# A change to a kernel

A Trainium2 kernel in Tile. Each change is traced through the code before it is run; then its result is given, and at the end why.

## The inputs

The reference program's inputs, by name, type and shape:

~~~text
x: float32 [128, 64, 512]
itok_B_1_198: int32 [128]
L0_cond_weights: float32 [200, 64, 64]
L0_ffn_W1: float32 [2048, 512]
L0_ffn_b1: float32 [2048]
L0_ffn_W2: float32 [512, 2048]
L0_ffn_b2: float32 [512]
~~~

## The kernel

This version passes the check below. Parts that the changes do not touch are left out, as marked.

~~~python
from contextlib import ExitStack
import concourse.bass as bass
import concourse.tile as tile
from concourse import bass_isa, mybir
from concourse._compat import with_exitstack
from concourse.masks import make_identity
F32 = mybir.dt.float32
BF16 = mybir.dt.bfloat16
F32R = mybir.dt.float32r
F8 = mybir.dt.float8e4
I8 = mybir.dt.int8
I32 = mybir.dt.int32
AF = mybir.ActivationFunctionType
ALU = mybir.AluOpType
AX = mybir.AxisListType
PSUM = bass.MemoryType.PSUM
P = 128
THRESHOLD = 0.05
QMAX = 7.0
EPS = 1e-8
class InOrder:
    def __init__(self, tc, engine):
        self._tc, self._engine = tc, engine
    def __getattr__(self, name):
        make = getattr(self._engine, name)
        return lambda *args, **kw: self._tc.keep_in_program_order(make(*args, **kw))
# ... lines 27 to 38 left out
):
    nc = tc.nc
    pe, act, dve, pool, sp = (
        InOrder(tc, e) for e in (nc.tensor, nc.scalar, nc.vector, nc.gpsimd, nc.sync)
    )
    B, C, T = x.shape
    S, _, D = weights.shape
    H = W1.shape[0]
    assert 2 * C == P and 2 * D == P and W1.shape[1] == T and C == D
    NT = T // P
    NH = H // P
    PAIRS = 4
    BLK = PAIRS * P
    NB = B // (2 * PAIRS)
    NG = 4
    GH = NH // NG
    WCH = GH * T
    LAG = 2
    SEVEN = range(2, 13)
    HALF = BLK // 2
    const = ctx.enter_context(tc.tile_pool(name="const", bufs=1))
    big = ctx.enter_context(tc.tile_pool(name="big", bufs=20))
    gather = ctx.enter_context(tc.tile_pool(name="gather", bufs=PAIRS))
    half = ctx.enter_context(tc.tile_pool(name="half", bufs=10))
    ps_c = ctx.enter_context(tc.tile_pool(name="ps_c", bufs=2, space=PSUM))
    ps_h = ctx.enter_context(tc.tile_pool(name="ps_h", bufs=2, space=PSUM))
    ps_y = ctx.enter_context(tc.tile_pool(name="ps_y", bufs=1, space=PSUM))
    x_blk = x.rearrange("(n j p) c t -> n (p c) j t", j=PAIRS, p=2)
    out_blk = out.rearrange("(n j p) c t -> n (p c) j t", j=PAIRS, p=2)
    def pair_of_pairs(h):
        return slice(h * PAIRS // 2, (h + 1) * PAIRS // 2)
    def load_x(n):
        xt = big.tile([P, PAIRS, T], F32, tag="big", name=f"xt_{n}")
        for h in range(2):
            js = pair_of_pairs(h)
            sp.dma_start(out=xt[:, js, :], in_=x_blk[n][:, js, :])
        return [xt[:, pair_of_pairs(h), :] for h in range(2)]
    def half_x(n, h):
        xt = half.tile([P, PAIRS // 2, T], F32, tag="half", name=f"xt_{n}_{h}")
        sp.dma_start(out=xt, in_=x_blk[n][:, pair_of_pairs(h), :])
        return xt
    def split_x(n):
        return [half_x(n, h) for h in range(2)]
    first = big.tile([P, 5, max(B, P)], F32, tag="big", name="first")
    cond_i = first[:, 0, :B].bitcast(I32)
    sp.dma_start(out=cond_i, in_=conditions.partition_broadcast(P))
    nat1, nat2 = [], []
    PIECES = [[slice(0, GH)], [slice(0, GH)], [slice(0, 2), slice(2, GH)]]
    PIECES.append([slice(0, 2), slice(2, 3), slice(3, GH)])
    for g in range(NG):
        w = big.tile([P, GH, T], F32, tag="big", name=f"nat1_{g}")
        rows1 = W1[g * GH * P : (g + 1) * GH * P, :].rearrange("(k p) t -> p k t", p=P)
        for ks in PIECES[g]:
            sp.dma_start(out=w[:, ks, :], in_=rows1[:, ks, :])
        nat1.append(w)
    x_next = load_x(0)
    b1n = first[:NH, 4, :P]
    sp.dma_start(out=b1n, in_=b1.rearrange("(k p) -> k p", p=P))
    for g in range(NG):
        w = big.tile([P, NT, GH * P], F32, tag="big", name=f"nat2_{g}")
        sp.dma_start(
            out=w,
            in_=W2[:, g * GH * P : (g + 1) * GH * P].rearrange("(i p) h -> p i h", p=P),
        )
        nat2.append(w)
    b2b = const.tile([P, T], F32)
    sp.dma_start(out=b2b, in_=b2.partition_broadcast(P))
    ident_b = const.tile([P, P], BF16)
    make_identity(nc, ident_b)
    ident_f = const.tile([P, P], F32)
    make_identity(nc, ident_f)
    ones_b = const.tile([P, P], BF16)
    pool.memset(ones_b, 1.0)
    ones_f = const.tile([P, P], F32)
    pool.memset(ones_f, 1.0)
    chan = const.tile([P, 1], I32)
    for h in range(2):
        pool.iota(chan[h * C : (h + 1) * C, :], pattern=[[0, 1]], base=0, channel_multiplier=1)
    chan_f = const.tile([P, 1], F32)
    dve.tensor_copy(chan_f, chan)
    rows = const.tile([P, B // 2], I32)
    cond_f = first[:, 1, :B]
    dve.tensor_copy(cond_f, cond_i)
    wrap = first[:, 2, :B]
    dve.tensor_scalar(wrap, cond_f, 0.0, float(S), ALU.is_lt, ALU.mult)
    dve.tensor_tensor(cond_f, cond_f, wrap, ALU.add)
    dve.tensor_scalar(cond_f, cond_f, 0.0, float(S - 1), ALU.max, ALU.min)
    cond_2 = cond_f.rearrange("p (j two) -> p j two", two=2)
    def half_of(h):
        return slice(h * C, (h + 1) * C)
    for h in range(2):
        dve.tensor_scalar(
            rows[half_of(h), :],
            cond_2[half_of(h), :, h],
            float(C),
            chan_f[half_of(h), :],
            ALU.mult,
            ALU.add,
        )
    table = weights.rearrange("s c d -> (s c) d")
    diag = const.tile([P, PAIRS, P], F32)
    pool.memset(diag, 0.0)
    def fetch(n, j):
        pair = n * PAIRS + j
        wg = gather.tile([P, D], F32, tag="wg", name=f"wg_{pair}")
        pool.indirect_dma_start(
            out=wg[:, :],
            out_offset=None,
            in_=table,
            in_offset=bass.IndirectOffsetOnAxis(ap=rows[:, pair : pair + 1], axis=0),
        )
        return wg
    def place(j, wg):
        for h in range(2):
            pool.tensor_copy(diag[half_of(h), j, h * D : (h + 1) * D], wg[half_of(h), :])
    def parts(n):
        return [big.tile([P, NT, BLK], F32R, tag="big", name=f"x{k}_{n}") for k in range(2)]
    def split(src, hi, lo, engine=dve):
        act.copy(hi, src)
        engine.tensor_tensor(lo, src, hi, ALU.subtract)
    def pair_of(xt, j):
        return xt[j // 2][:, j % 2, :]
    def mix(xp, j, pc):
        for c in range(NT):
            pe.matmul(
                out=pc[:, c, :],
                lhsT=xp[:, c * P : (c + 1) * P],
                rhs=diag[:, j, :],
                start=True,
                stop=True,
            )
    def condition(n, j, xp, two):
        pc = ps_c.tile([P, NT, P], F32, tag="pc", name=f"pc_{n}_{j}")
        mix(xp, j, pc)
        split(pc, *(t[:, :, j * P : (j + 1) * P] for t in two))
    w1t = big.tile([P, NH, NT, P], F8, tag="big", name="w1t")
    w1t_f = w1t.rearrange("p h c k -> p h (c k)")
    w2t = big.tile([P, NH, T], F8, tag="big", name="w2t")
    def spread(top1, out, wide_top):
        dve.tensor_copy(wide_top, top1.to_broadcast([P, P]))
        tops = ps_c.tile([P, P], F32, tag="pc", name=f"tops_{out.name}")
        pe.transpose(tops, wide_top, ident_f)
        return tops
    def thresholds(w, top, room):
        top1 = const.tile([P, 1], F32, name=f"top1_{w}")
        dve.tensor_reduce(top1, top, AX.X, ALU.max)
        delta = const.tile([P, 1], F32, name=f"delta_{w}")
        tops = spread(top1, delta, room)
        yield
        dve.tensor_reduce(delta, tops, AX.X, ALU.max)
        dve.tensor_scalar(delta, delta, THRESHOLD, None, ALU.mult)
        minus = const.tile([P, 1], F32, name=f"minus_{w}")
        dve.tensor_scalar(minus, delta, -1.0, None, ALU.mult)
        yield delta, minus
    def alpha_of(w, sums, count):
        dve.tensor_scalar(count, count, 1.0, None, ALU.max)
        dve.reciprocal(count, count)
        alpha = const.tile([P, 1], F32, name=f"alpha_{w}")
        dve.tensor_tensor(alpha, sums, count, ALU.mult)
        return alpha
    def turn(dst, src, name):
        pt = ps_c.tile([P, len(src), NT, P], BF16, tag="pc", name=f"pt_{name}")
        for i, tiles in enumerate(src):
            for c, t in enumerate(tiles):
                pe.transpose(pt[:, i, c, :], t, ident_b)
        return lambda engine, dst=dst, i=slice(0, len(src)): (
            engine.copy(dst, pt[:, i], saturate=False)
            if engine is act
            else engine.tensor_copy(dst, pt[:, i], saturate=False)
        )
    def turn1(g, i, sign):
        hc = g * GH + 2 * i
        return turn(
            w1t[:, hc : hc + 2],
            [
                [sign[:, (2 * i + k) * T + c * P :][:, :P] for c in range(NT)]
                for k in range(2)
            ],
            f"1_{g}_{i}",
        )
    def turn2(g, i, sign):
        hc = g * GH + 2 * i
        return turn(
            w2t[:, hc : hc + 2].rearrange("p k (c d) -> p k c d", c=NT),
            [
                [sign[:, c * GH * P + (2 * i + k) * P :][:, :P] for c in range(NT)]
                for k in range(2)
            ],
            f"2_{g}_{i}",
        )
    def flat(w):
        return w.rearrange("p a b -> p (a b)")
    signs = [big.tile([P, 2, WCH], BF16, tag="big", name=f"signs_{i}") for i in range(2)]
    junk = big.tile([P, 2, WCH], BF16, tag="big", name="junk")
    above, above_last = junk[:, 0, :], junk[:, 1, :]
    top_1 = const.tile([P, sum(map(len, PIECES))], F32)
    sums1 = const.tile([P, NG], F32)
    def sign1(g):
        act.activation(signs[g // 2][:, g % 2, :], flat(nat1[g]), AF.Sign)
    def abs1(g):
        if g == NG - 1:
            mags.append(big.tile([P, GH, T], F32, tag="big", name="mag"))
        else:
            mags.append(nat1[g])
        act.activation(flat(mags[g]), flat(nat1[g]), AF.Abs)
    mags = []
    idle = ps_h.tile([P, T], F32, tag="ph", name="idle")
    pool.memset(above[:, :T], 1.0)
    for _ in range(52):
        pe.matmul(out=idle, lhsT=ones_b, rhs=above[:, :T], start=True, stop=True)
    at = 0
    for g in range(NG):
        for ks in PIECES[g]:
            dve.tensor_reduce(
                top_1[:, at : at + 1],
# ... lines 254 to 259 left out
        if g < NG - 1:
            sign1(g)
            abs1(g)
    fetched = [fetch(0, j) for j in range(PAIRS)]
    for j in range(PAIRS):
        place(j, fetched[j])
    fetched = [fetch(1, j) for j in range(PAIRS)]
    two_next = parts(0)
    pcs = []
    def mix0(j):
        pc = ps_y.tile([P, NT, P], F32, tag=f"py{j}", name=f"pc_0_{j}")
        mix(pair_of(x_next, j), j, pc)
        pcs.append(pc)
    def hi0(j):
        act.copy(two_next[0][:, :, j * P : (j + 1) * P], pcs[j])
    def lo0(j):
        part = slice(j * P, (j + 1) * P)
        dve.tensor_tensor(
            two_next[1][:, :, part], pcs[j], two_next[0][:, :, part], ALU.subtract
        )
    find = thresholds("w1", top_1, first[:, 3, :P])
    next(find)
    delta1, minus1 = next(find)
    mix0(0)
    mix0(1)
    hi0(0)
    hi0(1)
    tern1 = {}
    def mask1(g, part=slice(0, WCH)):
        if g not in tern1:
            tern1[g] = big.tile([P, 2, WCH], BF16, tag="big", name=f"tern1_{g}")
        dve.tensor_scalar(
            tern1[g][:, 0, part], flat(mags[g])[:, part], delta1, None, ALU.is_gt
        )
    def signed1(g, part=slice(0, WCH)):
        both = tern1[g]
        dve.tensor_tensor(
            both[:, 1, part], both[:, 0, part], signs[g // 2][:, g % 2, part], ALU.mult
        )
    def count1(g, number, first, final):
        for i in range(WCH // T):
            pe.matmul(
                out=number,
                lhsT=ones_b,
                rhs=tern1[g][:, 0, i * T : (i + 1) * T],
                start=(first and i == 0),
                stop=(final and i == WCH // T - 1),
            )
    def above1(g):
        act.activation(
            above, flat(mags[g]), AF.Relu, bias=minus1, accum_out=sums1[:, g : g + 1]
        )
    parts1 = slice(0, WCH // 2), slice(WCH // 2, WCH)
    mask1(0, parts1[0])
    signed1(0, parts1[0])
    turned = turn1(0, 0, tern1[0][:, 1, :])
    lo0(0)
    lo0(1)
    mix0(2)
    mix0(3)
    pb = ps_c.tile([P, NH], F32, tag="pc", name="pb")
    pe.transpose(pb, b1n, ident_f[:NH, :NH])
    b1t = const.tile([P, NH], F32)
    wf1 = [half.tile([P, 2, NT, P], F32R, tag="half", name=f"wf1_{i}") for i in range(2)]
    w1f = [wf1[i // 2][:, i % 2] for i in range(4)]
    turned(act, w1f[0], 0)
    hi0(2)
    hi0(3)
    turned(act)
    sign1(3)
    lo0(2)
    lo0(3)
    mask1(0, parts1[1])
    signed1(0, parts1[1])
    dve.tensor_copy(b1t, pb)
    cond = {0: two_next}
    hidden = {}
    wide1 = {(0, 0): w1f[0]}
# ... lines 338 to 340 left out
    ymax = const.tile([P, NB + 1, PAIRS], F32)
    alpha = {}
    def widen1(n, hc):
        w = w1f[hc % 4] if n == 0 else w1f[hc % 2]
        pool.tensor_copy(w, w1t[:, hc])
        wide1[n, hc] = w
    def widen2(n, hc):
        if n == 0 and hc < NH - LAG:
            w = w2f[hc % 4]
        elif n == NB - 1 and hc == NH - 1:
            w = flat(w1f[0])
        else:
            w = w2f[hc % 2]
        pool.tensor_copy(w, w2t[:, hc])
        wide2[n, hc] = w
    def layer1(n, hc, ph, pieces=1):
        w = wide1.pop((n, hc))
        for i in range(pieces):
            part = slice(i * BLK // pieces, (i + 1) * BLK // pieces)
            for c in range(NT):
                for k in range(2):
                    pe.matmul(
                        out=ph[:, part],
                        lhsT=w[:, c, :],
                        rhs=cond[n][k][:, c, part],
                        start=(c == 0 and k == 0),
                        stop=(c == NT - 1 and k == 1),
                    )
    def bend(n, hc, ph, two, hf, engine=dve):
        act.activation(hf, ph, AF.Gelu, bias=b1t[:, hc : hc + 1], scale=alpha[1])
        if engine is None:
            act.copy(two[0], hf)
            open_low[n, hc] = lambda: dve.tensor_tensor(two[1], hf, two[0], ALU.subtract)
        else:
            split(hf, *two, engine)
        hidden[n, hc] = two
    open_low = {}
    def low(n, hc):
        open_low.pop((n, hc), lambda: None)()
    def layer2(n, hc, js=range(PAIRS)):
        two = hidden[n, hc]
        w = wide2[n, hc]
        if n not in ypsum:
            ypsum[n] = [
                ps_y.tile([P, T], F32, tag=f"py{j}", name=f"py{j}_{n}") for j in range(PAIRS)
            ]
        for j in js:
            for k in range(2):
                pe.matmul(
                    out=ypsum[n][j],
                    lhsT=two[k][:, j * P : (j + 1) * P],
                    rhs=w,
                    start=(hc == 0 and k == 0),
                    stop=(hc == NH - 1 and k == 1),
                )
    def result(n, j):
        if j == 0:
            ys.append(big.tile([P, PAIRS, T], F32, tag="big", name=f"y{n}"))
        dve.scalar_tensor_tensor(
            ys[n][:, j, :], ypsum[n][j], alpha[2], b2b, ALU.mult, ALU.add
        )
    def largest(n, j):
        dve.tensor_reduce(
            ymax[:, n, j : j + 1], ys[n][:, j, :], AX.X, ALU.max, apply_absolute_value=True
        )
    waiting = {}
    pairs0 = {}
    rings = [half.tile([P, 2, BLK], F32, tag="half", name=f"ring_{i}") for i in range(2)]
    ring = [rings[i // 2][:, i % 2, :] for i in range(4)]
    def early(hc):
        slot = (hc + 1) % 5
        if slot < 2:
            ph = ps_h.tile([P, BLK], F32, tag="ph", name=f"ph_0_{hc}")
        else:
            ph = ps_y.tile([P, BLK], F32, tag=f"py{slot - 2}", name=f"ph_0_{hc}")
        layer1(0, hc, ph, 2 if hc == 0 else 1)
        waiting[hc] = ph
    def early_bend(hc):
        if hc % 2 == 0:
            pairs0[hc // 2] = big.tile([P, 2, 2, BLK], F32R, tag="big", name=f"h_{hc}")
        h = pairs0[hc // 2]
        bend(
            0,
            hc,
            waiting.pop(hc),
            [h[:, hc % 2, k, :] for k in range(2)],
            ring[hc % 4],
            pool if hc in (0, 2, 4, 6, 8, 12, 14) else dve,
        )
    def alpha_1():
        total = ps_c.tile([P, NG], F32, tag="pc", name="total1")
        pe.matmul(out=total, lhsT=ones_f, rhs=sums1, start=True, stop=True)
        count = const.tile([P, 1], F32, name="count1")
        dve.tensor_reduce(count, number, AX.X, ALU.add)
        count_last = const.tile([P, 1], F32, name="count1_last")
        dve.tensor_reduce(count_last, number_last, AX.X, ALU.add)
        kept = const.tile([P, 1], F32, name="kept1")
        dve.tensor_reduce(kept, total, AX.X, ALU.add)
        dve.scalar_tensor_tensor(kept, count, delta1, kept, ALU.mult, ALU.add)
        dve.tensor_tensor(count, count, count_last, ALU.add)
        alpha[1] = alpha_of("w1", kept, count)
    top_2 = const.tile([P, NG], F32)
    delta = []
    signs2 = {}
    sums2 = const.tile([P, 2, NG], F32)
    def largest2(g):
        dve.tensor_reduce(
            top_2[:, g : g + 1], flat(nat2[g]), AX.X, ALU.max, apply_absolute_value=True
        )
    def signed2(g):
        delta2, minus2 = delta
        both = big.tile([P, 2, WCH], BF16, tag="big", name=f"tern2_{g}")
        signs2[g] = both
        dve.tensor_scalar(both[:, 0, :], flat(nat2[g]), minus2, None, ALU.is_lt)
        yield
        dve.scalar_tensor_tensor(
            both[:, 1, :], flat(nat2[g]), delta2, both[:, 0, :], ALU.is_gt, ALU.subtract
        )
        yield
    def sum2(g):
        both = signs2[g]
        act.activation(
            both[:, 0, :], both[:, 1, :], AF.Square, accum_out=sums2[:, 1, g : g + 1]
        )
        dve.tensor_tensor_reduce(
            out=flat(nat2[g]),
            in0=flat(nat2[g]),
            in1=both[:, 1, :],
            scale=1.0,
            scalar=0.0,
            op0=ALU.mult,
            op1=ALU.add,
            accum_out=sums2[:, 0, g : g + 1],
        )
    def alpha_2():
        total = ps_c.tile([P, 2, NG], F32, tag="pc", name="total2")
        pe.matmul(
            out=total.rearrange("p a g -> p (a g)"),
            lhsT=ones_f,
            rhs=sums2.rearrange("p a g -> p (a g)"),
            start=True,
            stop=True,
        )
        both = const.tile([P, 2], F32, name="both2")
        dve.tensor_reduce(both, total, AX.X, ALU.add)
        alpha[2] = alpha_of("w2", both[:, 0:1], both[:, 1:2])
    widen1(0, 1)
    early(0)
    mask1(1)
    turned = turn1(0, 1, tern1[0][:, 1, :])
    turned(act)
    widen1(0, 2)
    number = ps_y.tile([P, T], F32, tag="py3", name="number")
    count1(0, number, True, False)
    signed1(1)
    abs1(3)
    mask1(2)
    above1(0)
    above1(1)
    early(1)
    turned = turn1(1, 0, tern1[1][:, 1, :])
    count1(1, number, False, False)
    widen1(0, 3)
    mask1(3)
    turned(act)
    above1(2)
    early(2)
    widen1(0, 4)
    dve.tensor_tensor_reduce(
        out=above_last,
        in0=flat(mags[3]),
        in1=tern1[3][:, 0, :],
        scale=1.0,
        scalar=0.0,
        op0=ALU.mult,
        op1=ALU.add,
        accum_out=sums1[:, 3:4],
    )
    turned = turn1(1, 1, tern1[1][:, 1, :])
    count1(2, number, False, True)
    number_last = ps_c.tile([P, T], F32, tag="pc", name="number_last")
    count1(3, number_last, True, True)
    early(3)
    turned(dve)
    widen1(0, 5)
    for j in range(PAIRS):
        place(j, fetched[j])
    alpha_1()
    signed1(2)
    early(4)
    largest2(0)
    early_bend(0)
    x_next = load_x(1)
    two_next = parts(1)
    wf2 = [half.tile([P, 2, T], F32R, tag="half", name=f"wf2_{i}") for i in range(2)]
    w2f = [wf2[i // 2][:, i % 2, :] for i in range(4)]
    find = thresholds("w2", top_2, above.bitcast(F32)[:, :P])
    made = {}
    puts = {}
    def put(key):
        puts.pop(key)(act)
    def ahead(hc):
        if hc in (6, 7):
            puts[hc] = turn1(2, hc - 6, tern1[2][:, 1, :])
        if hc in (10, 11):
            puts[hc] = turn1(3, hc - 10, tern1[3][:, 1, :])
        if hc == 14:
            puts["2a"] = turn2(0, 0, signs2[0][:, 1, :])
        if hc == 15:
            puts["2b"] = turn2(0, 1, signs2[0][:, 1, :])
    def behind(hc):
        if hc in (6, 8, 10, 11):
            put({8: 7}.get(hc, hc))
        if hc in (5, 6, 8):
            largest2({5: 1, 6: 2, 8: 3}[hc])
        if hc == 7:
            signed1(3)
        if hc == 10:
            next(find)
            delta.extend(next(find))
            made[0] = signed2(0)
            next(made[0])
        if hc == 11:
            next(made[0])
        if hc == 14:
            put("2a")
        if hc == 15:
            widen2(0, 0)
    for hc in range(5, NH):
        ahead(hc)
        early(hc)
        if hc + 1 < NH:
            widen1(0, hc + 1)
        early_bend(hc - 4)
        behind(hc)
    widen2(0, 1)
    made[1] = signed2(1)
    next(made[1])
    early_bend(NH - 4)
    early_bend(NH - 3)
    put("2b")
    next(made[1])
    early_bend(NH - 2)
    early_bend(NH - 1)
    for hc in range(NH - LAG):
        if hc + 2 < NH - LAG:
            widen2(0, hc + 2)
        layer2(0, hc)
        g, i = divmod(hc, GH)
        if g + 1 < NG and i in (1, 2):
            turn2(g + 1, i - 1, signs2[g + 1][:, 1, :])(act)
        if g + 2 < NG:
            if i == 0:
                made[g + 2] = signed2(g + 2)
            if i in (0, 2):
                next(made[g + 2])
        if hc in (1, 3, 5, 7):
            condition(1, hc // 2, pair_of(x_next, hc // 2), two_next)
        if 8 <= hc < 8 + NG:
            sum2(hc - 8)
    cond[1] = two_next
    x_next, two_next, fetched = [], [], []
    hf = ring
    widen1(1, 0)
    widen2(0, NH - LAG)
    w1p = w1t_f.rearrange("p (k two) m -> p k two m", two=2)
    a11, a12 = w1p[:, :, 0, : 2 * P], w1p[:, :, 0, 2 * P :]
    a21, a22 = w1p[:, :, 1, : 2 * P], w1p[:, :, 1, 2 * P :]
    extra = {}
    def combine():
        w1s = big.tile([P, NH // 2, 4, 2 * P], F8, tag="big", name="w1s")
        extra["w1s"] = w1s
        s1, s2, s4, s3 = (w1s[:, :, i, :] for i in range(4))
        for out, in0, in1, op in (
            (s1, a21, a22, ALU.add),
            (s2, s1, a11, ALU.subtract),
            (s4, a12, s2, ALU.subtract),
            (s3, a11, a21, ALU.subtract),
        ):
            dve.tensor_tensor(out, in0, in1, op, saturate=False)
            yield
    def groups(k):
        w1s = extra["w1s"]
        return (
            ((0, 0, T, w1t_f[:, 2 * k]),),
            ((1, 0, T // 2, w1s[:, k, 0]), (1, T // 2, T, w1t_f[:, 2 * k + 1, T // 2 :])),
            ((2, 0, T, flat(w1s[:, k, 1:3])),),
            ((3, 0, T // 2, w1s[:, k, 3]),),
        )
    def widen7(k, g):
        for i, lo, hi, src in groups(k)[g]:
            pool.tensor_copy(flat(w1f[i])[:, lo:hi], src)
    def parts7(n):
        return (
            big.tile([P, 2, NT, HALF], F32R, tag="big", name=f"xb_{n}"),
            [big.tile([P, 4, 2, HALF], F32R, tag="big", name=f"xt{k}_{n}") for k in range(2)],
            half.tile([P, 2, 2, HALF], F32R, tag="half", name=f"xl_{n}"),
        )
    def condition7(n, j, xp, two):
        xb, xts, xl = two
        cols = slice(j * C, (j + 1) * C)
        pc = ps_c.tile([P, NT, P], F32, tag="pc", name=f"pc_{n}_{j}")
# ... lines 643 to 657 left out
    def quarter_x(n, j):
        sp.dma_start(out=extra["x"][:, j % 2, :], in_=x_blk[n][:, j, :])
    def product(out, w, b, first):
        for c in range(2):
            for k in range(2):
                pe.matmul(
                    out=out,
                    lhsT=w[:, c, :],
                    rhs=b[k][:, c, :],
                    start=(first and c == 0 and k == 0),
                    stop=(c == 1 and k == 1),
                    skip_group_check=True,
                )
    def seven(n, k, behind, second):
# ... lines 672 to 679 left out
        def tokens(t):
            return t.rearrange("p (j h d) -> p h j d", j=PAIRS, h=2)
        def turned(t):
            return t.rearrange("p (j d) -> p j d", j=PAIRS)
        def bend7(i, h):
            two = half.tile([P, 2, BLK], F32R, tag="half", name=f"h_{n}_{2 * k + i}")
            bend(n, 2 * k + i, h, [two[:, q, :] for q in range(2)], h, None)
# ... lines 687 to 715 left out
        behind(5)
        return lambda: bend7(1, hb)
    steps = [(n, hc) for n in range(NB) for hc in range(NH)]
    again = []
    dying = [flat(t).bitcast(F32).rearrange("p (j t) -> p j t", j=PAIRS) for t in (w1t_f, w2t)]
    def lend(t, n, hc):
        if n == NB - 1 and hc % (NH // PAIRS) == NH // PAIRS - 1:
            j = hc // (NH // PAIRS)
            sp.dma_start(out=dying[t][:, j, :], in_=x_blk[3 + t][:, j, :])
    def eight(s):
        n, hc = steps[s]
# ... lines 727 to 736 left out
        if n + 1 < NB:
            if hc == 0:
                if n + 1 == SEVEN[0]:
                    extra["x"] = half.tile([P, 2, T], F32, tag="half", name="x_quarters")
# ... lines 741 to 753 left out
        ph = ps_h.tile([P, BLK], F32, tag="ph", name=f"ph_{n}_{hc}")
        layer1(n, hc, ph)
        two = half.tile([P, 2, BLK], F32R, tag="half", name=f"h_{n}_{hc}")
# ... lines 757 to 784 left out
    def pair(n, k, finish):
# ... lines 786 to 788 left out
        before = steps[s - 2], steps[s - 1]
        def second(i):
            layer2(*before[i // PAIRS], [i % PAIRS])
        def results(js):
            if before[1][1] == NH - 1:
                for j in js:
                    result(n - 1, j)
        def behind(i):
            if i == 0:
                finish()
                widen2(*before[1])
                if k == 0:
                    two_next.append(parts7(n + 1) if n + 1 in SEVEN else parts(n + 1))
            if i == 1:
                low(*before[1])
                if leaves:
                    widen1(n + 1, 0)
                else:
                    widen7(ahead, 1)
                    widen7(ahead, 0)
                if k < PAIRS:
                    fetched.append(fetch(n + 1, k))
                if 2 <= k < 2 + PAIRS:
                    place(k - 2, fetched[PAIRS * (n - 1) + k - 2])
            if i == 2:
                if parting:
                    parting.pop()()
                if k == 1:
                    quarter_x(n + 1, 0)
                    quarter_x(n + 1, 1)
                if k in (4, 5):
                    quarter_x(n + 1, k - 2)
                widen2(*steps[s])
                if not leaves:
                    widen7(ahead, 2)
            if i == 3:
                results(range(2))
            if i == 4:
                if not leaves:
                    widen7(ahead, 3)
                if 3 <= k < 3 + PAIRS:
                    xp = extra["x"][:, (k - 3) % 2, :]
                    if n + 1 in SEVEN:
                        parting.append(condition7(n + 1, k - 3, xp, two_next[-1]))
                    else:
                        condition(n + 1, k - 3, xp, two_next[-1])
                    cond[n + 1] = two_next[-1]
                if k in (1, 2):
                    for j in (2 * k - 2, 2 * k - 1):
                        largest(n - 1, j)
            if i == 5:
                results(range(2, PAIRS))
# ... lines 841 to 844 left out
    while s < len(steps):
        n, hc = steps[s]
        if n in SEVEN:
            if s == SEVEN[0] * NH:
                extra["xy"] = [ps_h.tile([P, BLK], F32, tag="ph", name=f"xy_{i}") for i in range(2)]
                extra["z"] = ps_c.tile([P, BLK], F32, tag="pc", name="z")
# ... lines 851 to 863 left out
    for _ in range(2):
# ... lines 865 to 869 left out
        for hc in range(NH - 1 - LAG, NH):
# ... lines 871 to 876 left out
    ymax1 = const.tile([P, 1], F32)
# ... lines 878 to 880 left out
    scale = const.tile([P, 1], F32, name="scale")
# ... lines 882 to 884 left out
    inverse = const.tile([P, 1], F32)
# ... lines 886 to 888 left out
    AHEAD = len(xs)
# ... lines 890 to 909 left out
_INS = [
# ... lines 911 to 918 left out
def kernel(**inputs):
    import numpy as np
    import concourse.bacc as bacc
    from concourse.bass_utils import run_bass_kernel_spmd
    nc = bacc.Bacc("TRN2", target_bir_lowering=False, num_devices=1)
    arrays, args = {}, []
    for name in _INS:
        a = np.ascontiguousarray(inputs[name])
        arrays[f"in_{name}"] = a
        args.append(
            nc.dram_tensor(
                f"in_{name}", a.shape, mybir.dt.from_np(a.dtype), kind="ExternalInput"
            ).ap()
        )
    shape = inputs["x"].shape
    args.append(nc.dram_tensor("out_0", shape, F32, kind="ExternalOutput").ap())
    with tile.TileContext(nc) as tc:
        tile_cond_ternary_ffn(tc, *args)
    r = run_bass_kernel_spmd(nc, [arrays], core_ids=[0])
    return r.results[0]["out_0"]
~~~

## The check

Each version is built for the chip and then run in the instruction-level simulator with its race detector on. The run must end, and the outputs must be finite and agree with the reference within bounds. A version can fail by a data race, a semaphore race, a deadlock, NaN or inf, wrong values, a read of memory that it has not written, or a refusal by the build. The simulator fills memory that was never written with NaN and refuses most reads of bytes that still belong to an earlier tile. Tile gives a tile its slot at its first write; tiles of one tag take their slots in the order in which the code first writes them, while other ready work may be reordered; a deadlock over slots is found when the kernel is built.

## Change 1, to the kernel above

~~~diff
--- before.py
+++ after.py
@@ -43,10 +43,9 @@
     )
     B, C, T = x.shape
     S, _, D = weights.shape
-    H = W1.shape[0]
-    assert 2 * C == P and 2 * D == P and W1.shape[1] == T and C == D
     NT = T // P
-    NH = H // P
+    NH = W1.shape[1]
+    assert 2 * C == P and 2 * D == P and C == D and W1.shape == (P, NH, NT, P)
     PAIRS = 4
     BLK = PAIRS * P
     NB = B // (2 * PAIRS)
@@ -79,62 +78,49 @@
         return xt
     def split_x(n):
         return [half_x(n, h) for h in range(2)]
-    first = big.tile([P, 5, max(B, P)], F32, tag="big", name="first")
-    cond_i = first[:, 0, :B].bitcast(I32)
-    sp.dma_start(out=cond_i, in_=conditions.partition_broadcast(P))
+    first = big.tile([P, 4, P], F32, tag="big", name="first")
+    cond_i, cond_f, wrap = (first[:, i, : B // 2] for i in range(3))
+    cond_i = cond_i.bitcast(I32)
+    act.dma_start(out=cond_i, in_=conditions)
     nat1, nat2 = [], []
     PIECES = [[slice(0, GH)], [slice(0, GH)], [slice(0, 2), slice(2, GH)]]
     PIECES.append([slice(0, 2), slice(2, 3), slice(3, GH)])
+    W1f = W1.rearrange("p k c h -> p k (c h)")
     for g in range(NG):
         w = big.tile([P, GH, T], F32, tag="big", name=f"nat1_{g}")
-        rows1 = W1[g * GH * P : (g + 1) * GH * P, :].rearrange("(k p) t -> p k t", p=P)
         for ks in PIECES[g]:
-            sp.dma_start(out=w[:, ks, :], in_=rows1[:, ks, :])
+            sp.dma_start(out=w[:, ks, :], in_=W1f[:, g * GH :, :][:, ks, :])
         nat1.append(w)
     x_next = load_x(0)
-    b1n = first[:NH, 4, :P]
-    sp.dma_start(out=b1n, in_=b1.rearrange("(k p) -> k p", p=P))
+    b1t = const.tile([P, NH], F32)
+    sp.dma_start(out=b1t, in_=b1)
     for g in range(NG):
-        w = big.tile([P, NT, GH * P], F32, tag="big", name=f"nat2_{g}")
-        sp.dma_start(
-            out=w,
-            in_=W2[:, g * GH * P : (g + 1) * GH * P].rearrange("(i p) h -> p i h", p=P),
-        )
+        w = big.tile([P, GH, T], F32, tag="big", name=f"nat2_{g}")
+        sp.dma_start(out=w, in_=W2[:, g * GH : (g + 1) * GH, :])
         nat2.append(w)
     b2b = const.tile([P, T], F32)
     sp.dma_start(out=b2b, in_=b2.partition_broadcast(P))
-    ident_b = const.tile([P, P], BF16)
-    make_identity(nc, ident_b)
+    ones_b = const.tile([P, P], BF16)
+    pool.memset(ones_b, 1.0)
     ident_f = const.tile([P, P], F32)
     make_identity(nc, ident_f)
-    ones_b = const.tile([P, P], BF16)
-    pool.memset(ones_b, 1.0)
     ones_f = const.tile([P, P], F32)
     pool.memset(ones_f, 1.0)
+    unused = const.tile([P, 1], F32)
+    act.activation(unused, ones_f[:, :1], AF.Gelu)
     chan = const.tile([P, 1], I32)
     for h in range(2):
         pool.iota(chan[h * C : (h + 1) * C, :], pattern=[[0, 1]], base=0, channel_multiplier=1)
     chan_f = const.tile([P, 1], F32)
     dve.tensor_copy(chan_f, chan)
     rows = const.tile([P, B // 2], I32)
-    cond_f = first[:, 1, :B]
     dve.tensor_copy(cond_f, cond_i)
-    wrap = first[:, 2, :B]
     dve.tensor_scalar(wrap, cond_f, 0.0, float(S), ALU.is_lt, ALU.mult)
     dve.tensor_tensor(cond_f, cond_f, wrap, ALU.add)
     dve.tensor_scalar(cond_f, cond_f, 0.0, float(S - 1), ALU.max, ALU.min)
-    cond_2 = cond_f.rearrange("p (j two) -> p j two", two=2)
+    dve.tensor_scalar(rows, cond_f, float(C), chan_f, ALU.mult, ALU.add)
     def half_of(h):
         return slice(h * C, (h + 1) * C)
-    for h in range(2):
-        dve.tensor_scalar(
-            rows[half_of(h), :],
-            cond_2[half_of(h), :, h],
-            float(C),
-            chan_f[half_of(h), :],
-            ALU.mult,
-            ALU.add,
-        )
     table = weights.rearrange("s c d -> (s c) d")
     diag = const.tile([P, PAIRS, P], F32)
     pool.memset(diag, 0.0)
@@ -171,9 +157,6 @@
         pc = ps_c.tile([P, NT, P], F32, tag="pc", name=f"pc_{n}_{j}")
         mix(xp, j, pc)
         split(pc, *(t[:, :, j * P : (j + 1) * P] for t in two))
-    w1t = big.tile([P, NH, NT, P], F8, tag="big", name="w1t")
-    w1t_f = w1t.rearrange("p h c k -> p h (c k)")
-    w2t = big.tile([P, NH, T], F8, tag="big", name="w2t")
     def spread(top1, out, wide_top):
         dve.tensor_copy(wide_top, top1.to_broadcast([P, P]))
         tops = ps_c.tile([P, P], F32, tag="pc", name=f"tops_{out.name}")
@@ -196,45 +179,19 @@
         alpha = const.tile([P, 1], F32, name=f"alpha_{w}")
         dve.tensor_tensor(alpha, sums, count, ALU.mult)
         return alpha
-    def turn(dst, src, name):
-        pt = ps_c.tile([P, len(src), NT, P], BF16, tag="pc", name=f"pt_{name}")
-        for i, tiles in enumerate(src):
-            for c, t in enumerate(tiles):
-                pe.transpose(pt[:, i, c, :], t, ident_b)
-        return lambda engine, dst=dst, i=slice(0, len(src)): (
-            engine.copy(dst, pt[:, i], saturate=False)
-            if engine is act
-            else engine.tensor_copy(dst, pt[:, i], saturate=False)
-        )
-    def turn1(g, i, sign):
-        hc = g * GH + 2 * i
-        return turn(
-            w1t[:, hc : hc + 2],
-            [
-                [sign[:, (2 * i + k) * T + c * P :][:, :P] for c in range(NT)]
-                for k in range(2)
-            ],
-            f"1_{g}_{i}",
-        )
-    def turn2(g, i, sign):
-        hc = g * GH + 2 * i
-        return turn(
-            w2t[:, hc : hc + 2].rearrange("p k (c d) -> p k c d", c=NT),
-            [
-                [sign[:, c * GH * P + (2 * i + k) * P :][:, :P] for c in range(NT)]
-                for k in range(2)
-            ],
-            f"2_{g}_{i}",
-        )
     def flat(w):
         return w.rearrange("p a b -> p (a b)")
     signs = [big.tile([P, 2, WCH], BF16, tag="big", name=f"signs_{i}") for i in range(2)]
+    masks = [big.tile([P, 2, WCH], BF16, tag="big", name=f"masks_{i}") for i in range(2)]
+    terns = [big.tile([P, 2, WCH], BF16, tag="big", name=f"terns_{i}") for i in range(2)]
     junk = big.tile([P, 2, WCH], BF16, tag="big", name="junk")
     above, above_last = junk[:, 0, :], junk[:, 1, :]
     top_1 = const.tile([P, sum(map(len, PIECES))], F32)
     sums1 = const.tile([P, NG], F32)
+    def group1(tiles, g):
+        return tiles[g // 2][:, g % 2, :]
     def sign1(g):
-        act.activation(signs[g // 2][:, g % 2, :], flat(nat1[g]), AF.Sign)
+        act.activation(group1(signs, g), flat(nat1[g]), AF.Sign)
     def abs1(g):
         if g == NG - 1:
             mags.append(big.tile([P, GH, T], F32, tag="big", name="mag"))
@@ -244,7 +201,7 @@
     mags = []
     idle = ps_h.tile([P, T], F32, tag="ph", name="idle")
     pool.memset(above[:, :T], 1.0)
-    for _ in range(52):
+    for _ in range(54):
         pe.matmul(out=idle, lhsT=ones_b, rhs=above[:, :T], start=True, stop=True)
     at = 0
     for g in range(NG):
@@ -263,7 +220,6 @@
     fetched = [fetch(0, j) for j in range(PAIRS)]
     for j in range(PAIRS):
         place(j, fetched[j])
-    fetched = [fetch(1, j) for j in range(PAIRS)]
     two_next = parts(0)
     pcs = []
     def mix0(j):
@@ -280,28 +236,27 @@
     find = thresholds("w1", top_1, first[:, 3, :P])
     next(find)
     delta1, minus1 = next(find)
-    mix0(0)
-    mix0(1)
+    for j in range(PAIRS):
+        mix0(j)
     hi0(0)
     hi0(1)
-    tern1 = {}
     def mask1(g, part=slice(0, WCH)):
-        if g not in tern1:
-            tern1[g] = big.tile([P, 2, WCH], BF16, tag="big", name=f"tern1_{g}")
         dve.tensor_scalar(
-            tern1[g][:, 0, part], flat(mags[g])[:, part], delta1, None, ALU.is_gt
+            group1(masks, g)[:, part], flat(mags[g])[:, part], delta1, None, ALU.is_gt
         )
     def signed1(g, part=slice(0, WCH)):
-        both = tern1[g]
         dve.tensor_tensor(
-            both[:, 1, part], both[:, 0, part], signs[g // 2][:, g % 2, part], ALU.mult
+            group1(terns, g)[:, part],
+            group1(masks, g)[:, part],
+            group1(signs, g)[:, part],
+            ALU.mult,
         )
     def count1(g, number, first, final):
         for i in range(WCH // T):
             pe.matmul(
                 out=number,
                 lhsT=ones_b,
-                rhs=tern1[g][:, 0, i * T : (i + 1) * T],
+                rhs=group1(masks, g)[:, i * T : (i + 1) * T],
                 start=(first and i == 0),
                 stop=(final and i == WCH // T - 1),
             )
@@ -310,39 +265,24 @@
             above, flat(mags[g]), AF.Relu, bias=minus1, accum_out=sums1[:, g : g + 1]
         )
     parts1 = slice(0, WCH // 2), slice(WCH // 2, WCH)
-    mask1(0, parts1[0])
-    signed1(0, parts1[0])
-    turned = turn1(0, 0, tern1[0][:, 1, :])
-    lo0(0)
-    lo0(1)
-    mix0(2)
-    mix0(3)
-    pb = ps_c.tile([P, NH], F32, tag="pc", name="pb")
-    pe.transpose(pb, b1n, ident_f[:NH, :NH])
-    b1t = const.tile([P, NH], F32)
     wf1 = [half.tile([P, 2, NT, P], F32R, tag="half", name=f"wf1_{i}") for i in range(2)]
     w1f = [wf1[i // 2][:, i % 2] for i in range(4)]
-    turned(act, w1f[0], 0)
-    hi0(2)
-    hi0(3)
-    turned(act)
-    sign1(3)
-    lo0(2)
-    lo0(3)
-    mask1(0, parts1[1])
-    signed1(0, parts1[1])
-    dve.tensor_copy(b1t, pb)
     cond = {0: two_next}
     hidden = {}
-    wide1 = {(0, 0): w1f[0]}
+    wide1 = {}
     wide2 = {}
     ypsum = {}
     ys = []
     ymax = const.tile([P, NB + 1, PAIRS], F32)
     alpha = {}
     def widen1(n, hc):
-        w = w1f[hc % 4] if n == 0 else w1f[hc % 2]
-        pool.tensor_copy(w, w1t[:, hc])
+        if n == 0:
+            w = w1f[hc % 4]
+            g, i = divmod(hc, GH)
+            pool.tensor_copy(flat(w), group1(terns, g)[:, i * T : (i + 1) * T])
+        else:
+            w = w1f[hc % 2]
+            pool.tensor_copy(flat(w), w1t[:, hc])
         wide1[n, hc] = w
     def widen2(n, hc):
         if n == 0 and hc < NH - LAG:
@@ -351,13 +291,19 @@
             w = flat(w1f[0])
         else:
             w = w2f[hc % 2]
-        pool.tensor_copy(w, w2t[:, hc])
+        if n == 0 and hc < NH - LAG:
+            g, i = divmod(hc, GH)
+            pool.tensor_copy(w, group1(terns2, g)[:, i * T : (i + 1) * T])
+        else:
+            pool.tensor_copy(w, w2t[:, hc])
         wide2[n, hc] = w
-    def layer1(n, hc, ph, pieces=1):
+    def layer1(n, hc, ph, pieces=1, between=None):
         w = wide1.pop((n, hc))
         for i in range(pieces):
             part = slice(i * BLK // pieces, (i + 1) * BLK // pieces)
             for c in range(NT):
+                if between is not None and c == NT // 2:
+                    between()
                 for k in range(2):
                     pe.matmul(
                         out=ph[:, part],
@@ -405,33 +351,28 @@
         )
     waiting = {}
     pairs0 = {}
-    rings = [half.tile([P, 2, BLK], F32, tag="half", name=f"ring_{i}") for i in range(2)]
-    ring = [rings[i // 2][:, i % 2, :] for i in range(4)]
-    def early(hc):
+    rings = [half.tile([P, 2, BLK], F32, tag="half", name=f"ring_{i}") for i in range(6)]
+    ring = [t[:, i, :] for t in rings for i in range(2)]
+    def early(hc, between=None):
         slot = (hc + 1) % 5
         if slot < 2:
             ph = ps_h.tile([P, BLK], F32, tag="ph", name=f"ph_0_{hc}")
         else:
             ph = ps_y.tile([P, BLK], F32, tag=f"py{slot - 2}", name=f"ph_0_{hc}")
-        layer1(0, hc, ph, 2 if hc == 0 else 1)
+        layer1(0, hc, ph, 2 if hc == 0 else 1, between)
         waiting[hc] = ph
     def early_bend(hc):
         if hc % 2 == 0:
             pairs0[hc // 2] = big.tile([P, 2, 2, BLK], F32R, tag="big", name=f"h_{hc}")
-        h = pairs0[hc // 2]
-        bend(
-            0,
-            hc,
-            waiting.pop(hc),
-            [h[:, hc % 2, k, :] for k in range(2)],
-            ring[hc % 4],
-            pool if hc in (0, 2, 4, 6, 8, 12, 14) else dve,
-        )
+        two = [pairs0[hc // 2][:, hc % 2, k, :] for k in range(2)]
+        on_pool = hc % 2 == 0 and hc < NH - 2
+        bend(0, hc, waiting.pop(hc), two, ring[hc % len(ring)], pool if on_pool else None)
     def alpha_1():
+        count = const.tile([P, 1], F32, name="count1")
+        dve.tensor_reduce(count, number, AX.X, ALU.add)
+        yield
         total = ps_c.tile([P, NG], F32, tag="pc", name="total1")
         pe.matmul(out=total, lhsT=ones_f, rhs=sums1, start=True, stop=True)
-        count = const.tile([P, 1], F32, name="count1")
-        dve.tensor_reduce(count, number, AX.X, ALU.add)
         count_last = const.tile([P, 1], F32, name="count1_last")
         dve.tensor_reduce(count_last, number_last, AX.X, ALU.add)
         kept = const.tile([P, 1], F32, name="kept1")
@@ -441,31 +382,32 @@
         alpha[1] = alpha_of("w1", kept, count)
     top_2 = const.tile([P, NG], F32)
     delta = []
-    signs2 = {}
     sums2 = const.tile([P, 2, NG], F32)
+    terns2 = []
+    def group2(g):
+        return group1(terns2, g)
     def largest2(g):
         dve.tensor_reduce(
             top_2[:, g : g + 1], flat(nat2[g]), AX.X, ALU.max, apply_absolute_value=True
         )
     def signed2(g):
         delta2, minus2 = delta
-        both = big.tile([P, 2, WCH], BF16, tag="big", name=f"tern2_{g}")
-        signs2[g] = both
-        dve.tensor_scalar(both[:, 0, :], flat(nat2[g]), minus2, None, ALU.is_lt)
-        yield
+        below = junk[:, g % 2, :]
+        if g % 2 == 0:
+            terns2.append(big.tile([P, 2, WCH], BF16, tag="big", name=f"terns2_{g}"))
+        dve.tensor_scalar(below, flat(nat2[g]), minus2, None, ALU.is_lt)
         dve.scalar_tensor_tensor(
-            both[:, 1, :], flat(nat2[g]), delta2, both[:, 0, :], ALU.is_gt, ALU.subtract
-        )
-        yield
+            group2(g), flat(nat2[g]), delta2, below, ALU.is_gt, ALU.subtract
+        )
+    def count2(g):
+        act.activation(
+            junk[:, g % 2, :], group2(g), AF.Square, accum_out=sums2[:, 1, g : g + 1]
+        )
     def sum2(g):
-        both = signs2[g]
-        act.activation(
-            both[:, 0, :], both[:, 1, :], AF.Square, accum_out=sums2[:, 1, g : g + 1]
-        )
         dve.tensor_tensor_reduce(
             out=flat(nat2[g]),
             in0=flat(nat2[g]),
-            in1=both[:, 1, :],
+            in1=group2(g),
             scale=1.0,
             scalar=0.0,
             op0=ALU.mult,
@@ -484,126 +426,129 @@
         both = const.tile([P, 2], F32, name="both2")
         dve.tensor_reduce(both, total, AX.X, ALU.add)
         alpha[2] = alpha_of("w2", both[:, 0:1], both[:, 1:2])
+    fetched = [fetch(1, 0)]
+    mask1(0, parts1[0])
+    signed1(0, parts1[0])
+    widen1(0, 0)
     widen1(0, 1)
+    lo0(0)
+    lo0(1)
+    hi0(2)
+    hi0(3)
+    lo0(2)
+    lo0(3)
+    fetched += [fetch(1, 1)]
     early(0)
-    mask1(1)
-    turned = turn1(0, 1, tern1[0][:, 1, :])
-    turned(act)
+    early(1)
+    mask1(0, parts1[1])
+    signed1(0, parts1[1])
     widen1(0, 2)
+    widen1(0, 3)
+    fetched += [fetch(1, j) for j in range(2, PAIRS)]
+    abs1(3)
+    for g in range(NG - 1):
+        above1(g)
+    sign1(3)
     number = ps_y.tile([P, T], F32, tag="py3", name="number")
     count1(0, number, True, False)
+    mask1(1)
     signed1(1)
-    abs1(3)
+    widen1(0, 4)
     mask1(2)
-    above1(0)
-    above1(1)
-    early(1)
-    turned = turn1(1, 0, tern1[1][:, 1, :])
+    mask1(3)
+    early(2)
     count1(1, number, False, False)
-    widen1(0, 3)
-    mask1(3)
-    turned(act)
-    above1(2)
-    early(2)
-    widen1(0, 4)
+    count1(2, number, False, True)
+    number_last = ps_c.tile([P, T], F32, tag="pc", name="number_last")
+    count1(3, number_last, True, True)
     dve.tensor_tensor_reduce(
         out=above_last,
         in0=flat(mags[3]),
-        in1=tern1[3][:, 0, :],
+        in1=group1(masks, 3),
         scale=1.0,
         scalar=0.0,
         op0=ALU.mult,
         op1=ALU.add,
         accum_out=sums1[:, 3:4],
     )
-    turned = turn1(1, 1, tern1[1][:, 1, :])
-    count1(2, number, False, True)
-    number_last = ps_c.tile([P, T], F32, tag="pc", name="number_last")
-    count1(3, number_last, True, True)
-    early(3)
-    turned(dve)
-    widen1(0, 5)
+    find = alpha_1()
+    next(find)
+    early(3, lambda: next(find, None))
     for j in range(PAIRS):
         place(j, fetched[j])
-    alpha_1()
     signed1(2)
+    widen1(0, 5)
     early(4)
-    largest2(0)
     early_bend(0)
-    x_next = load_x(1)
-    two_next = parts(1)
+    widen1(0, 6)
     wf2 = [half.tile([P, 2, T], F32R, tag="half", name=f"wf2_{i}") for i in range(2)]
     w2f = [wf2[i // 2][:, i % 2, :] for i in range(4)]
     find = thresholds("w2", top_2, above.bitcast(F32)[:, :P])
-    made = {}
-    puts = {}
-    def put(key):
-        puts.pop(key)(act)
     def ahead(hc):
-        if hc in (6, 7):
-            puts[hc] = turn1(2, hc - 6, tern1[2][:, 1, :])
-        if hc in (10, 11):
-            puts[hc] = turn1(3, hc - 10, tern1[3][:, 1, :])
+        if hc == 11:
+            next(find)
+            signed1(3)
+    def behind(hc):
+        if 5 <= hc < 5 + NG:
+            largest2(hc - 5)
+        if hc == 11:
+            delta.extend(next(find))
+            signed2(0)
+        if hc == 12:
+            low(0, 1)
+            low(0, 3)
+            signed2(1)
         if hc == 14:
-            puts["2a"] = turn2(0, 0, signs2[0][:, 1, :])
+            widen2(0, 0)
         if hc == 15:
-            puts["2b"] = turn2(0, 1, signs2[0][:, 1, :])
-    def behind(hc):
-        if hc in (6, 8, 10, 11):
-            put({8: 7}.get(hc, hc))
-        if hc in (5, 6, 8):
-            largest2({5: 1, 6: 2, 8: 3}[hc])
-        if hc == 7:
-            signed1(3)
-        if hc == 10:
-            next(find)
-            delta.extend(next(find))
-            made[0] = signed2(0)
-            next(made[0])
-        if hc == 11:
-            next(made[0])
-        if hc == 14:
-            put("2a")
-        if hc == 15:
-            widen2(0, 0)
+            widen2(0, 1)
     for hc in range(5, NH):
         ahead(hc)
         early(hc)
-        if hc + 1 < NH:
-            widen1(0, hc + 1)
+        if hc + 2 < NH:
+            widen1(0, hc + 2)
         early_bend(hc - 4)
         behind(hc)
-    widen2(0, 1)
-    made[1] = signed2(1)
-    next(made[1])
-    early_bend(NH - 4)
-    early_bend(NH - 3)
-    put("2b")
-    next(made[1])
-    early_bend(NH - 2)
-    early_bend(NH - 1)
+    for hc in range(NH - 4, NH):
+        early_bend(hc)
+    for hc in (5, 7, 9, 11):
+        low(0, hc)
+    w1t = big.tile([P, NH, T], F8, tag="big", name="w1t")
+    x_next = load_x(1)
+    def kept(t, g, tiles):
+        act.copy(flat(t[:, g * GH : (g + 1) * GH]), group1(tiles, g), saturate=False)
     for hc in range(NH - LAG):
         if hc + 2 < NH - LAG:
             widen2(0, hc + 2)
         layer2(0, hc)
-        g, i = divmod(hc, GH)
-        if g + 1 < NG and i in (1, 2):
-            turn2(g + 1, i - 1, signs2[g + 1][:, 1, :])(act)
-        if g + 2 < NG:
-            if i == 0:
-                made[g + 2] = signed2(g + 2)
-            if i in (0, 2):
-                next(made[g + 2])
-        if hc in (1, 3, 5, 7):
-            condition(1, hc // 2, pair_of(x_next, hc // 2), two_next)
-        if 8 <= hc < 8 + NG:
-            sum2(hc - 8)
+        if hc == 0:
+            signed2(2)
+        if hc == 1:
+            for i in (13, 14, 15):
+                low(0, i)
+        if hc < NG:
+            kept(w1t, hc, terns)
+        if hc == 3:
+            signed2(3)
+        if hc == 4:
+            two_next = parts(1)
+            w2t = big.tile([P, NH, T], F8, tag="big", name="w2t")
+        if 4 <= hc < 4 + 2 * NG:
+            g = (hc - 4) // 2
+            if hc % 2 == 0:
+                count2(g)
+            else:
+                kept(w2t, g, terns2)
+        if hc in (5, 7, 9, 11):
+            j = (hc - 5) // 2
+            condition(1, j, pair_of(x_next, j), two_next)
+            sum2(j)
     cond[1] = two_next
     x_next, two_next, fetched = [], [], []
-    hf = ring
+    hf = ring[:2]
     widen1(1, 0)
     widen2(0, NH - LAG)
-    w1p = w1t_f.rearrange("p (k two) m -> p k two m", two=2)
+    w1p = w1t.rearrange("p (k two) m -> p k two m", two=2)
     a11, a12 = w1p[:, :, 0, : 2 * P], w1p[:, :, 0, 2 * P :]
     a21, a22 = w1p[:, :, 1, : 2 * P], w1p[:, :, 1, 2 * P :]
     extra = {}
@@ -622,8 +567,8 @@
     def groups(k):
         w1s = extra["w1s"]
         return (
-            ((0, 0, T, w1t_f[:, 2 * k]),),
-            ((1, 0, T // 2, w1s[:, k, 0]), (1, T // 2, T, w1t_f[:, 2 * k + 1, T // 2 :])),
+            ((0, 0, T, w1t[:, 2 * k]),),
+            ((1, 0, T // 2, w1s[:, k, 0]), (1, T // 2, T, w1t[:, 2 * k + 1, T // 2 :])),
             ((2, 0, T, flat(w1s[:, k, 1:3])),),
             ((3, 0, T // 2, w1s[:, k, 3]),),
         )
@@ -717,7 +662,7 @@
         return lambda: bend7(1, hb)
     steps = [(n, hc) for n in range(NB) for hc in range(NH)]
     again = []
-    dying = [flat(t).bitcast(F32).rearrange("p (j t) -> p j t", j=PAIRS) for t in (w1t_f, w2t)]
+    dying = [flat(t).bitcast(F32).rearrange("p (j t) -> p j t", j=PAIRS) for t in (w1t, w2t)]
     def lend(t, n, hc):
         if n == NB - 1 and hc % (NH // PAIRS) == NH // PAIRS - 1:
             j = hc // (NH // PAIRS)
@@ -916,6 +861,12 @@
     "L0_ffn_W2",
     "L0_ffn_b2",
 ]
+LAID_OUT = {
+    "itok_B_1_198": lambda a: a.reshape(-1, 2).T.repeat(P // 2, axis=0),
+    "L0_ffn_W1": lambda a: a.reshape(-1, P, a.shape[1] // P, P).transpose(3, 0, 2, 1),
+    "L0_ffn_b1": lambda a: a.reshape(-1, P).T,
+    "L0_ffn_W2": lambda a: a.reshape(a.shape[0], -1, P).transpose(2, 1, 0),
+}
 def kernel(**inputs):
     import numpy as np
     import concourse.bacc as bacc
@@ -923,7 +874,7 @@
     nc = bacc.Bacc("TRN2", target_bir_lowering=False, num_devices=1)
     arrays, args = {}, []
     for name in _INS:
-        a = np.ascontiguousarray(inputs[name])
+        a = np.ascontiguousarray(LAID_OUT.get(name, np.asarray)(np.asarray(inputs[name])))
         arrays[f"in_{name}"] = a
         args.append(
             nc.dram_tensor(
~~~

### Trace

1. Hunks in order.
- Shapes: `NH` comes from `W1.shape[1]`, and W1 is [P, NH, NT, P].
- Loads: `first` shrinks to [P, 4, P]; conditions arrive as [P, B/2] on ACT's queue; W1, b1 and W2 arrive pre-transposed; `rows` becomes one DVE instruction.
- Constants: `ident_b` goes, and a Gelu into `unused` is added.
- The `turn*` helpers (PE transposes in tag "pc") go, along with the early `w1t`/`w2t`.
- Tag "big": `masks` and `terns` (two tiles each) replace the `tern1_g` tiles.
- PSUM: all four `mix0` come early; tag "pc" loses `pb` and the `pt_` tiles.
- `widen1` for n = 0 reads `terns`, and `widen2` for n = 0 and `hc < NH - LAG` reads `terns2`.
- Tag "half": six rings instead of two; `early_bend` passes `None` for odd hc and for hc 14.
- `alpha_1` becomes a generator, resumed inside `early(3)`.
- The w2 ternary work uses `junk` and `terns2`; `kept` fills `w1t`/`w2t` afterwards.
- The schedule is rewritten: `ahead`, `behind`, the `hc + 2` widening distance, and the `low` calls.
- `hf = ring[:2]`; `LAID_OUT` reorders inputs on the host.

2. Sizes. `range(NH - LAG)`, the constants 14 and 15, and the pieces ending in `slice(3, GH)` fit NH = 16 and GH = 4. One [P, 512] F32 PSUM tile is 2 KiB per partition; T = 512, NT = 4, BLK = 512 and WCH = 2048. A "big" tile is 8 KiB per partition.

3. Do the host layouts match? W1 [H, T] becomes reshape(16, 128, 4, 128) and transpose(3, 0, 2, 1): [t inside chunk, k, c, h]. `lhsT=w[:, c, :]` then has t on partitions and h in columns, as the contraction needs. W2 becomes [h inside chunk, k, t], which fits `rhs=w`. b1 is [P, NH], which `bias=b1t[:, hc : hc + 1]` reads. Conditions become two rows, each repeated 64 times, so partitions 0-63 take even tokens and 64-127 odd ones, as the old two half instructions did. These agree.

4. PSUM: `pc_0_j` takes the four "py" banks. `early` uses `slot = (hc + 1) % 5`: hc 0 takes ph, 1 py0, 2 py1, 3 py2, 4 ph, 5 ph, 6 py0. `early(1)` needs `lo0(0)`, already emitted. `number` in py3 needs `lo0(3)`, already emitted. `early(6)` needs `early_bend(1)`, which is in trip 5. `early(15)` needs `early_bend(10)`, in trip 14. No cycle.

5. `alpha_1`: the first `next(find)` emits the count reduction. `early(3, ...)` calls `between()` at c = 2, once, since pieces = 1. The matmul into `total1` is in another bank, so the open group in py2 keeps its bits: the Trainium skill's PSUM page limits the clear to the bank of the output. `alpha[1]` is set before `early_bend(0)`. Its sums come from `above1(0..2)` and the reduce into column 3, all emitted earlier.

6. Rings: 12 entries. `early_bend(13)` rewrites ring[1], whose delayed reader `low(0, 1)` is emitted in `behind(12)`. `early_bend(12)` is called after the loop, as are 13, 14 and 15. ring[3] for hc 15 follows `low(0, 3)`. Lows 5, 7, 9 and 11 come after the bends; 13, 14 and 15 come at layer-2 trip 1. Each precedes the `layer2` that reads it. "half" holds wf1 2 + rings 6 + wf2 2 = 10 tiles in 10 slots. The uses of `hf` are in left-out lines of `seven` and `eight`, so its shorter list is not judged.

7. "big" slots, by first write: `first` 1, nat1 5, xt_0 6, nat2 10, junk 11, signs 13, x0/x1 15, masks_0 16, terns_0 17, mag 18, masks_1 19, terns_1 20. h_0 is the 21st, but xt_0 and `first` are finished by then. After the bends, nat2 4, junk 1, terns 2, terns2_0 1 and h 8 make 16; xt_1, terns2_2 and w1t make 19. The `terns` are finished after `kept(w1t, 3)`, before w2t and the two parts are written. No deadlock shows.

8. New reads: who writes `terns` before each `widen1`? For n = 0, `pool.tensor_copy(flat(w), group1(terns, g)[:, i * T : (i + 1) * T])` with `g, i = divmod(hc, GH)`.
- hc 0 and 1 follow `signed1(0, parts1[0])`, columns 0-1023.
- hc 2 and 3 follow `signed1(0, parts1[1])`.
- hc 4 to 6 follow `signed1(1)`, whole group.
- In the loop, trip 5 widens 7 (group 1), and trips 6 to 9 widen 8 to 11 (group 2), after `signed1(2)`. These close.
- Trip 10: `if hc + 2 < NH: widen1(0, hc + 2)` gives hc = 12, g = 3, i = 0. It reads `terns[1][:, 1, 0:512]`.

9. Is `signed1(3)` emitted before trip 10's widening? The old call in `behind` at `hc == 7` is deleted. The only call now is in `ahead`, under `if hc == 11:`, after `next(find)`. The trip order is `ahead(10)`, which does nothing, `early(10)`, `widen1(0, 12)`, `early_bend(6)`, `behind(10)`, which does nothing; only then `ahead(11)` with `signed1(3)`. `signed1(2)` wrote only `terns[1][:, 0, :]`. Nothing else writes the other half. The read therefore precedes its write in code order.

10. Could scheduling swap the two? Dependencies follow code order, so the pair is a read followed by a write: `signed1(3)` on DVE must wait for the pool copy. The DVE write cannot supply the copy's data. `terns_1` already owns its slot from `signed1(2)`, so the second half has either never been written (NaN) or holds an earlier tile's bytes. Both are reads of memory this tile has not written, on every schedule. Had it gone on, chunk 12 would feed `early(12)` with that data and spread to the output.

11. Remaining places. `widen1(0, 13)` in trip 11 follows `ahead(11)` and is good, as are 14 and 15. `signs[1]` half 1 is written by `sign1(3)`, and `masks[1]` by `mask1(3)`, both earlier. `widen2(0, 0)` in trip 14 follows `signed2(0)` in trip 11; chunk 4 is widened at layer-2 trip 2, after `signed2(1)`; chunk 8 at trip 6 follows `signed2(2)`, and chunk 12 at trip 10 follows `signed2(3)`. `kept(w1t, 3, terns)` is late enough. `wide_top` in `junk` is read by the transpose before `signed2(0)` rewrites it, an order that Tile tracks.

12. Weighing: one certain fault, the pool copy for chunk 12 running one trip ahead of `signed1(3)`. NaN in the output would be a consequence, but the read of unwritten bytes is met first. The forecast is a failure at that read.

Verdict before the run: it reads memory that it has not written, or goes out of bounds (chance of passing: 4 in 100).

### Result

The version read memory that it had not written, or went out of bounds.

~~~text
RuntimeError: Attempt to read data for sbuf tensor terns_1_133 (id: 31) accessed memory that's uninitialized
~~~

## Trying a fix

Steps 8 to 10 found this. The message's `terns_1` (the 133 looks like a generated suffix) is the tile whose half 1 is read by `widen1(0, 12)` in trip 10, while `signed1(3)` waits under `if hc == 11:`. Only that call must move to `ahead(10)`; `next(find)` can stay.

~~~diff
--- before.py
+++ after.py
@@ -486,7 +486,8 @@
     find = thresholds("w2", top_2, above.bitcast(F32)[:, :P])
     def ahead(hc):
+        if hc == 10:
+            signed1(3)
         if hc == 11:
             next(find)
-            signed1(3)
     def behind(hc):
         if 5 <= hc < 5 + NG:
~~~

`signed1(3)` now writes all of `terns[1][:, 1, :]` before the copies for chunks 12 to 15, and its inputs from `mask1(3)` and `sign1(3)` are long written. It adds no tile and moves no first write of one, so slot counts stay. The remaining risk is a second fault hidden behind this one, most likely in left-out lines that use the rings, `w1t` or the half slots. Chance of passing: 85 in 100.

The patched version passed the check.

The pass confirms that `signed1(3)` in `ahead(10)` is early enough and that no second fault stops the simulator; the patched version was not run on a chip. The patch cures the fault and gives up no part of the change. The cause's "Only that call must move to `ahead(10)`" names one place too narrowly: any printed point after `mask1(3)` and `sign1(3)` and before trip 10's widening also orders the write first. No other printed place needs mending.

## Why change 1 failed

The rule comes from the code: when a reader is emitted before its only writer, Tile can only hold the write back behind the read, so the write cannot supply the data.

In the earlier kernel `signed1(3)` ran in `behind(7)`, the turn into `w1t` came in trip 10, and the widening distance was one, so chunk 12 was widened at trip 11.

On a chip (not run) the copy would take stale SBUF bytes as the weights of chunk 12, so the result would be harmed.

The trace in hindsight. One detail of step 7 is off: x1 is first written by `lo0(0)`, which stands after `mask1(0, parts1[0])` and `signed1(0, parts1[0])`, so masks_0 and terns_0 are the 15th and 16th "big" tiles and x1 is the 17th; the total of 20 is unchanged. Steps 8 and 9 decided it, and they hold. Step 10 left open whether the half was never written or held an earlier tile's bytes; the message says uninitialized. The slot and ring counts of steps 6 and 7 (10 "half" tiles, 20 "big" slots before `h_0`) recount the same, and the pass of the patched version is consistent with them in the simulator. Step 6 set aside the use of `hf`, which lies in left-out lines; the patched version keeps that list.

To carry over. When a read is moved earlier, its writer is moved later, or the read is given a new source tile, list for each part of the source the place that first reads it and the place that emits its writer. A half of a tile filled by an earlier group does not cover the other half.
